# A change to a kernel

A Trainium2 kernel in raw Bass. Each change is traced through the code before it is run; then its result is given, and at the end why.

## The inputs

The reference program's inputs, by name, type and shape:

~~~text
x: float32 [128, 32, 512]
cond_128: float32 [128, 128]
fside_S_0: float32 [32]
L0_cond_W0: float32 [128, 128]
L0_cond_b0: float32 [128]
L0_cond_W1: float32 [128, 128]
L0_cond_b1: float32 [128]
L0_cond_W2: float32 [128, 8]
L0_cond_b2: float32 [8]
L0_cond_weight: float32 [8, 32, 32, 1]
L0_cond_bias_k: float32 [8, 32]
L0_attn_Wq: float32 [512, 512]
L0_attn_Wk: float32 [512, 128]
L0_attn_Wv: float32 [512, 128]
L0_attn_Wo: float32 [512, 512]
L0_cond2_weight: float32 [32, 8, 9]
L0_cond2_c_weight: float32 [32, 128]
L0_ffn_base_W: float32 [512, 512]
L0_ffn_base_b: float32 [512]
L0_ffn_router_W: float32 [15, 512]
L0_ffn_router_b: float32 [15]
L0_ffn_A: float32 [8, 16, 512]
L0_ffn_B: float32 [8, 512, 16]
L0_ffn_expert_map: int32 [15]
~~~

## The kernel

This version passes the check below. Parts that the changes do not touch are left out, as marked.

~~~python
from contextlib import ExitStack
import numpy as np
import concourse.bass as bass
from concourse import mybir
F32 = mybir.dt.float32
F32R = mybir.dt.float32r
BF16 = mybir.dt.bfloat16
I32 = mybir.dt.int32
ALU = mybir.AluOpType
ACT = mybir.ActivationFunctionType
AX = mybir.AxisListType
P = 128
B = 128
S = 32
D = 512
NB = P // S
G = B // NB
HD = 16
HALF = HD // 2
NKV = 8
NQ = 4
KC = D // P
PH = 4
TAPS = 9
PAD = 4
SHIFTS = 3
CG = 8
NE = 8
RANK = 16
NR = 2 * NE - 1
NAR = 256
LORA_SCALE = 2.0
NCOND = 8
VW = HD + 1
MASKED = -1e30
C_ID = 0
C_CAUSAL = C_ID + P
C_KV = C_CAUSAL + S
C_SEQ = C_KV + NKV
# ... lines 40 to 59 left out
def live(u):
    return not isinstance(u, int) or 0 <= u < G
def peeled(t, n):
    return isinstance(t, int) and t == n
# ... lines 64 to 66 left out
def build(nc, x, cond, fside, cW0, cb0, cW1, cb1, cW2, cb2, cweight, cbias, Wq, Wk, Wv, Wo,
          convw, convc, baseW, baseb, routerW, routerb, loraA, loraB, emap, const, out):
    with ExitStack() as ctx:
        def sb(name, shape, dt=F32):
            return ctx.enter_context(nc.sbuf_tensor(name, shape, dt))
        def sem(name):
            return ctx.enter_context(nc.semaphore(name))
        cst = sb("cst", [P, C_N])
        ident = cst[:, C_ID:C_ID + P]
        kvmask = cst[:, C_KV:C_KV + NKV]
        seqmask = cst[:, C_SEQ:C_SEQ + NB]
        ident16 = sb("ident16", [P, P], BF16)
        causal16 = sb("causal16", [P, D], BF16)
        wqkv_hi = sb("wqkv_hi", [P, KC, D + 2 * P], F32R)
        wqkv_lo = sb("wqkv_lo", [P, KC, D + 2 * P], F32R)
        wo_hi = sb("wo_hi", [P, NQ, D], F32R)
        wo_lo = sb("wo_lo", [P, NQ, D], F32R)
        base_hi = sb("base_hi", [P, PH, D], F32R)
        base_lo = sb("base_lo", [P, PH, D], F32R)
        ar_hi = sb("ar_hi", [P, PH, NAR], F32R)
        ar_lo = sb("ar_lo", [P, PH, NAR], F32R)
        lora_hi = sb("lora_hi", [P, D], F32R)
        lora_lo = sb("lora_lo", [P, D], F32R)
        mixw = sb("mixw", [P, G, NB, S])
        mixb = sb("mixb", [P, B * S])
        convb = sb("convb", [P, B * S])
        convW = sb("convW", [P, SHIFTS, PH, S])
        basebB = sb("basebB", [P, D])
        routerbB = sb("routerbB", [P, NR])
        emapB = sb("emapB", [P, NR], I32)
# ... lines 97 to 99 left out
        rawq = raw[:, 0:2048].rearrange("p (c n) -> p c n", c=KC)
        rawkv = raw[:, 2048:3072].rearrange("p (c n) -> p c n", c=KC)
        rawA = raw[:, 3072:3584]
        rawB = raw[:, 3584:4096].rearrange("p (j e r) -> p j e r", e=NE, j=PH)
        rawR = raw[:, 4096:4608]
        sx = raw[:, 0:1024]
        pr = raw[:, 1024:2048]
        prT = raw[:, 2048:3072].rearrange("p (k n) -> p k n", k=NKV)
        raw2 = sb("raw2", [P, 4 * D])
        rawo = raw2[:, :].rearrange("p (g n) -> p g n", g=NQ)
        on = raw2[:, 0:D].rearrange("p (b n) -> p b n", b=NB)
        x1 = raw2[:, D:2 * D].rearrange("p (j n) -> p j n", j=PH)
        x1b = raw2[:, 2 * D:3 * D].rearrange("p (j n) -> p j n", j=PH)
        outS = raw2[:, 3 * D:4 * D]
# ... lines 114 to 125 stand in the diff
        cW2S = sb("cW2S", [P, NCOND])
        cb0S = sb("cb0S", [P, 1])
        cb1S = sb("cb1S", [P, 1])
        cb2B = sb("cb2B", [P, NCOND])
# ... lines 130 to 140 stand in the diff
        cvS = sb("cvS", [S, CG * TAPS])
        cvT = sb("cvT", [P, TAPS, S])
        warm = sb("warm", [P, 1])
        xm = sb("xm", [P, D])
        xr = sb("xr", [P, D])
        ys = sb("ys", [P, D])
        y_hi = sb("y_hi", [P, D], F32R)
        y_lo = sb("y_lo", [P, D], F32R)
# ... lines 149 to 158 left out
        x1ph = sb("x1ph", [P, NB, P + 2])
# ... lines 160 to 169 left out
        rest = sb("rest", [P, NR])
        sel = sb("sel", [P, NR])
        selE = sb("selE", [P, NE, NR])
# ... lines 173 to 176 left out
        mixb_dram = nc.dram_tensor("mixb_dram", [B, S], F32, kind="Internal").ap()
        convb_dram = nc.dram_tensor("convb_dram", [B, S], F32, kind="Internal").ap()
# ... lines 179 to 185 stand in the diff
        mixb_in2, wq_lo_pool, pads_sb, q_ps = sem("mixb_in2"), sem("wq_lo_pool"), sem("pads_sb"), sem("q_ps")
        h1_ps, h1_sb, h2_ps, h2_sb = sem("h1_ps"), sem("h1_sb"), sem("h2_ps"), sem("h2_sb")
        lg_ps, aM, aE, aZ, att_sb = sem("lg_ps"), sem("aM"), sem("aE"), sem("aZ"), sem("att_sb")
        attT_ps, attT_sb = sem("attT_ps"), sem("attT_sb")
        ctx_ps, ctx_sb, aggb_ps, aggb_sb = sem("ctx_ps"), sem("ctx_sb"), sem("aggb_ps"), sem("aggb_sb")
# ... lines 191 to 198 stand in the diff
        wqkv_hi_sb, wqkv_lo_sb, wo_hi_sb, wo_lo_sb = sem("wqkv_hi_sb"), sem("wqkv_lo_sb"), sem("wo_hi_sb"), sem("wo_lo_sb")
        emapF_sb, prep_sb = sem("emapF_sb"), sem("prep_sb")
        xm_in, xr_in, out_st = sem("xm_in"), sem("xr_in"), sem("out_st")
        ph_act, ph_dve = sem("ph_act"), sem("ph_dve")
        y_ps, ys_sb, y_hi_sb, y_lo_sb = sem("y_ps"), sem("ys_sb"), sem("y_hi_sb"), sem("y_lo_sb")
        qkv_ps, rope_t, qk_sb, vm_sb = sem("qkv_ps"), sem("rope_t"), sem("qk_sb"), sem("vm_sb")
        qT_ps, qT_sb, kT_sb = sem("qT_ps"), sem("qT_sb"), sem("kT_sb")
        s_ps, mx_sb, sx_sb, p_sb = sem("s_ps"), sem("mx_sb"), sem("sx_sb"), sem("p_sb")
        pT_ps, pT_sb, o_ps, rz_sb, on_sb = sem("pT_ps"), sem("pT_sb"), sem("o_ps"), sem("rz_sb"), sem("on_sb")
# ... lines 208 to 214 left out
        x_g = x.rearrange("(g b) s d -> g (b s) d", b=NB)
        out_g = out.rearrange("(g b) s d -> g (b s) d", b=NB)
        def group(ap, u):
            return ap[bass.ds(u, 1), :, :].rearrange("a p n -> (a p) n")
# ... lines 219 to 225 left out
        def by_phase(copy, phases):
            for j in phases:
                for b in range(NB):
                    last = copy(x1ph[S * j:S * (j + 1), b, 1:P + 1], x1[S * b:S * (b + 1), j, :])
# ... lines 230 to 232 left out
        def _(sp):
            sp.dma_start(condS[:, :], cond).then_inc(ld["cond"], 16)
            sp.dma_start(cst[:, :], const).then_inc(ld["const"], 16)
            sp.dma_start(cW0S[:, :], cW0).then_inc(ld["cW0"], 16)
            sp.dma_start(cb0S[:, :], cb0.rearrange("(p a) -> p a", a=1)).then_inc(ld["cb0"], 16)
            sp.dma_start(cbiasS[:, :], cbias).then_inc(ld["cbias"], 16)
            sp.dma_start(cvS[:, :], convw.rearrange("o i k -> o (i k)")).then_inc(ld["convw"], 16)
            sp.dma_start(ccS[:, :], convc).then_inc(ld["cc"], 16)
# ... lines 241 to 276 stand in the diff
                    wait(sp, x1_sb, t - 1)
                    sp.dma_start(xr[:, :], group(x_g, t - 1)).then_inc(xr_in, 16)
# ... lines 279 to 285 stand in the diff
                steps(t)
            with sp.Fori(3, G - 2) as t:
# ... lines 288 to 292 left out
        def _(pe):
            mm = nc.tensor.matmul
            def product(dst, left, right):
                n = 0
                for c in range(len(left)):
                    (lh, ll), (rh, rl) = left[c], right[c]
                    for a, b in ((lh, rh), (lh, rl), (ll, rh)):
                        last = mm(dst, a, b, start=(n == 0), stop=(n == 3 * len(left) - 1))
                        n += 1
                return last
            pe.wait_ge(ld["const"], 16)
            pe.wait_ge(ld["cond"], 16)
            nc.tensor.transpose(ps[:, 0, 0:P], condS[:, :], ident).then_inc(cT_ps, 1)
            pe.wait_ge(cT_sb, 1)
            pe.wait_ge(ld["cW0"], 16)
            mm(ps[:, 1, 0:P], cW0S[:, :], condT[:, :], start=True, stop=True).then_inc(h1_ps, 1)
# ... lines 309 to 330 stand in the diff
                for k in range(TAPS):
                    last = nc.tensor.transpose(ps[:, 7, (TAPS - 1 - k) * S:(TAPS - k) * S],
                                               cvR[:, k, :, :].rearrange("o c i -> o (c i)"),
                                               cst[0:S, C_ID:C_ID + S])
# ... lines 335 to 354 stand in the diff
                                               rawR[0:NR, :].rearrange("o (p j) -> o j p", j=PH)[:, j, :],
                                               cst[0:NR, C_ID:C_ID + NR])
                    if j % 2:
# ... lines 358 to 366 stand in the diff
                pe.wait_ge(xm_in, 16 * (u + 1))
                wait(pe, out_sb, u - 2)
                for c in range(KC):
                    last = mm(ps[:, 6, c * P:(c + 1) * P], xm[:, c * P:(c + 1) * P],
                              mixw[:, bass.ds(u, 1), :, :].rearrange("p a b o -> p (a b o)"),
                              start=True, stop=True)
                last.then_inc(y_ps, 1)
            def qkv(t):
                pe.wait_ge(y_hi_sb, t + 1)
                pe.wait_ge(y_lo_sb, t + 1)
                wait(pe, sx_sb, 2 * t)
# ... lines 378 to 390 stand in the diff
            def project(u):
                pe.wait_ge(oT_hi_sb, u + 1)
                pe.wait_ge(oT_lo_sb, u + 1)
                o = [tuple(w[:, g, :, :].rearrange("p b q -> p (b q)") for w in (oT_hi, oT_lo)) for g in range(NQ)]
                product(ps[:, 4, :], o, [(wo_hi[:, g, :], wo_lo[:, g, :]) for g in range(NQ)]).then_inc(wo_ps, 1)
            def transpose_qk(t):
                pe.wait_ge(qk_sb, t + 1)
                for g in range(NQ):
# ... lines 399 to 403 left out
            def base(u):
# ... lines 405 to 435 left out
            def transpose_p(t):
                pe.wait_ge(p_sb, 2 * (t + 1))
                for k in range(NKV):
                    last = nc.tensor.transpose(ps[:, 2 + k // 4, (k % 4) * P:(k % 4 + 1) * P], pr[:, k * P:(k + 1) * P], ident)
                    if k % 4 == 3:
                        last.then_inc(pT_ps, 1)
            def values(t):
                wait(pe, zs_sb, t)
                for k in range(NKV):
                    if k % 4 == 0:
                        pe.wait_ge(pT_sb, 2 * t + 1 + k // 4)
                    last = mm(ps[:, 4 + k // 4, (k % 4) * NB * VW:(k % 4 + 1) * NB * VW], prT[:, k, :],
# ... lines 448 to 455 left out
            def transpose_o(t):
                pe.wait_ge(on_sb, t + 1)
                wait(pe, ys_sb, t + 2 if live(t + 1) else 0)
                for b in range(NB):
                    last = nc.tensor.transpose(ps[:, 6, b * P:(b + 1) * P], on[:, b, :], ident)
                last.then_inc(oT_ps, 1)
            def steps(t):
                if live(t):
# ... lines 464 to 470 stand in the diff
                if live(t - 1):
# ... lines 472 to 487 stand in the diff
                    conv(t - 1)
# ... lines 489 to 503 stand in the diff
                    heads(t - 1)
                if live(t):
# ... lines 506 to 508 left out
        def _(act):
            act.dma_start(cW1S[:, :], cW1).then_inc(ld["cW1"], 16)
# ... lines 511 to 516 stand in the diff
            act.wait_ge(warm_sb, 1)
            nc.scalar.activation(warm[:, :], warm[:, :], ACT.Gelu)
            act.wait_ge(h1_ps, 1)
            act.wait_ge(ld["cb0"], 16)
# ... lines 521 to 537 stand in the diff
                    copy(wo_hi[:, g, :].rearrange("p (j n) -> p j n", j=PH),
                         rawo[:, g, :].rearrange("p (n j) -> p j n", j=PH)).then_inc(wo_hi_sb, 1)
# ... lines 540 to 549 stand in the diff
                    act.wait_ge(pads_sb, 1)
                    copy(ar_hi[:, 2 * h:2 * h + 2, 0:P + NR],
                         ps[:, 4 + h, :].rearrange("p (c n) -> p c n", c=2)[:, :, 0:P + NR]).then_inc(ar_hi_sb, 1)
            def steps(t):
                if live(t - 1):
                    act.wait_ge(oT_ps, t)
                    copy(oT_hi[:, :, :, :], ps[:, 6, :].rearrange("p (b g q) -> p g b q", b=NB, g=NQ)).then_inc(oT_hi_sb, 1)
# ... lines 557 to 585 stand in the diff
                        copy(prT[:, 4 * h:4 * h + 4, :].rearrange("p k n -> p (k n)"), ps[:, 2 + h, :]).then_inc(pT_sb, 1)
                if live(t - 1):
                    act.wait_ge(zs_sb, t)
                    copy(z_hi[:, :, :].rearrange("p j n -> p (j n)"), zs).then_inc(z_hi_sb, 1)
# ... lines 590 to 595 stand in the diff
            iterate(act, steps)
        @block.gpsimd
        def _(pool):
# ... lines 599 to 628 stand in the diff
                    nc.gpsimd.tensor_tensor(wo_lo[:, g, :].rearrange("p (j n) -> p j n", j=PH),
                                            rawo[:, g, :].rearrange("p (n j) -> p j n", j=PH),
# ... lines 631 to 648 stand in the diff
                    wait(pool, out_sb, t - 1)
                    nc.gpsimd.tensor_tensor(x1b, x1, basebB[:, :].rearrange("p (n j) -> p j n", j=PH),
                                            ALU.add).then_inc(x1b_sb, 1)
            iterate(pool, steps)
        @block.vector
        def _(dve):
            v = nc.vector
            def minus(dst, value, hi):
                return v.tensor_tensor(dst, value, hi.bitcast(F32), ALU.subtract)
            v.memset(warm[:, :], 0.0).then_inc(warm_sb, 1)
            dve.wait_ge(cT_ps, 1)
            v.tensor_copy(condT[:, :], ps[:, 0, 0:P]).then_inc(cT_sb, 1)
            v.tensor_copy(ident16[:, :], ident)
# ... lines 662 to 667 stand in the diff
            dve.wait_ge(cc_ps, 1)
            v.tensor_copy(ccT[:, :], ps[:, 3, 0:S]).then_inc(cc_sb, 1)
            dve.wait_ge(ctx_ps, 1)
            dve.wait_ge(ld["fside"], 16)
# ... lines 672 to 699 stand in the diff
                                cst[:, C_CONV:C_CONV + S].unsqueeze(1).broadcast_to([P, TAPS, S]), ALU.mult).then_inc(cv_sb, 1)
                dve.wait_ge(cv_sb, 1)
                dve.wait_ge(pads_sb, 1)
                for j in range(PH):
                    for s in range(SHIFTS):
                        at = TAPS - 1 - (PH * (s - 1) + j + PAD)
                        lo, hi = max(0, -at), min(PH, TAPS - at)
                        v.tensor_copy(convW[S * j:S * (j + 1), s, lo:hi, :], cvT[S * j:S * (j + 1), at + lo:at + hi, :])
# ... lines 708 to 714 stand in the diff
                dve.wait_ge(emapF_sb, 1)
                v.tensor_tensor(selE[:, :, :], emapF[:, :].unsqueeze(1).broadcast_to([P, NE, NR]),
                                cst[:, C_E:C_E + NE].unsqueeze(2).broadcast_to([P, NE, NR]), ALU.is_equal).then_inc(emapF_sb, 1)
                dve.wait_ge(emapF_sb, 2)
# ... lines 719 to 725 stand in the diff
                    last = minus(ar_lo[:, 2 * h:2 * h + 2, 0:P + NR],
                                 ps[:, 4 + h, :].rearrange("p (c n) -> p c n", c=2)[:, :, 0:P + NR],
                                 ar_hi[:, 2 * h:2 * h + 2, 0:P + NR])
                last.then_inc(prep_sb, 1)
                dve.wait_ge(ld["routerbB"], 16)
            def route(u):
                dve.wait_ge(ar_sb, u + 1)
                v.tensor_tensor(lg[:, :], arS[:, P:P + NR], routerbB[:, :], ALU.add).then_inc(lg_sb, 1)
# ... lines 734 to 786 left out
            def normalize(t):
                o5 = ps[:, 4:6, 0:4 * NB * VW].rearrange("p a (k b c) -> p a k b c", k=4, b=NB)
                for a in range(2):
# ... lines 790 to 792 left out
                    last = v.tensor_tensor(on.rearrange("p b (k d) -> p k b d", d=HD)[:, 4 * a:4 * a + 4, :, :],
# ... lines 794 to 796 left out
            def steps(t):
                if live(t - 1):
                    dve.wait_ge(oT_ps, t)
                    dve.wait_ge(oT_hi_sb, t)
                    minus(oT_lo[:, :, :, :], ps[:, 6, :].rearrange("p (b g q) -> p g b q", b=NB, g=NQ),
# ... lines 802 to 804 left out
                if live(t):
# ... lines 806 to 814 stand in the diff
                    wait(dve, x1b_sb, t - 1)
                    v.tensor_tensor(x1, ps[:, 4, :].rearrange("p (j n) -> p j n", j=PH),
# ... lines 817 to 825 stand in the diff
                if live(t - 2):
                    dve.wait_ge(hwT_hi_sb, t - 1)
                    minus(hwT_lo[:, :], ps[:, 7, 0:P], hwT_hi[:, :]).then_inc(hwT_lo_sb, 1)
# ... lines 829 to 836 stand in the diff
                    wait(dve, out_st, 16 * (t - 2))
                    v.tensor_tensor(outS.rearrange("p (n j) -> p j n", j=PH),
                                    ps[:, 6, :].rearrange("p (j n) -> p j n", j=PH), x1b, ALU.add).then_inc(out_sb, 1)
                if peeled(t, 1):
                    dve.wait_ge(convb_in, 16)
                if live(t - 1):
                    dve.wait_ge(z_ps, t)
                    v.tensor_tensor(zs.rearrange("p (j n) -> p j n", j=PH), ps[:, 5, :].rearrange("p (j n) -> p j n", j=PH),
# ... lines 845 to 853 stand in the diff
                    v.tensor_tensor(ys[:, :].rearrange("p (c n) -> p c n", c=KC), ps[:, 6, :].rearrange("p (c n) -> p c n", c=KC),
# ... lines 855 to 863 stand in the diff
_INS = ["x", "cond_128", "fside_S_0", "L0_cond_W0", "L0_cond_b0", "L0_cond_W1", "L0_cond_b1", "L0_cond_W2",
# ... lines 865 to 881 left out
~~~

## The check

Each version is built for the chip and then run in the instruction-level simulator with its race detector on. The run must end, and the outputs must be finite and agree with the reference within bounds. A version can fail by a data race, a semaphore race, a deadlock, NaN or inf, wrong values, a read of memory that it has not written, or a refusal by the build. The simulator fills memory that was never written with NaN and refuses most reads of bytes that still belong to an earlier tile.

## Change 1, to the kernel above

~~~diff
--- before.py
+++ after.py
@@ -114,12 +114,19 @@
         raw3 = sb("raw3", [P, 4 * D])
         rawbase = raw3[:, :].rearrange("p (j n) -> p j n", j=PH)
         zs = raw3[:, 0:D]
-        aggS = raw3[:, 0:S * S].rearrange("p (i o) -> p i o", i=S)
-        cwI = raw2[0:NCOND, 0:S * S].rearrange("k (i o) -> k i o", i=S)
+        aggS = convb[:, 0:S * S].rearrange("p (i o) -> p i o", i=S)
+        cwI = convb[0:NCOND, S * S:2 * S * S].rearrange("k (i o) -> k i o", i=S)
+        cwL = convb[:, 2 * S * S:2 * S * S + 2 * S].rearrange("p (h i) -> p h i", h=2)
+        cwB = convb[:, 2 * S * S + 2 * S:2 * S * S + 2 * S + 2 * P].rearrange("p (h b i) -> p h b i", h=2, b=NB)
+        weighed = convb[:, 3 * S * S:3 * S * S + S * NCOND].rearrange("p (k o) -> p k o", k=NCOND)
+        biasR = convb[0:NCOND, 3 * S * S + 512:3 * S * S + 512 + P]
+        ones8 = convb[0:NCOND, 3 * S * S + 768:3 * S * S + 768 + P]
+        mix0 = convb[:, 3 * S * S + 900:3 * S * S + 900 + S]
         network = sb("network", [P, D + P])
         condS, cW0S, cW1S, h1, h2 = (network[:, P * n:P * n + P] for n in range(5))
         t1 = network[:, :]
         t2 = sb("t2", [P, D + P])
+        h2r = t2[:, 0:P]
         condT = sb("condT", [P, P])
         ccS = sb("ccS", [S, P])
         ccT = sb("ccT", [P, S])
@@ -130,11 +137,12 @@
         cbiasS = sb("cbiasS", [NCOND, S])
         cwS = sb("cwS", [NCOND, S, S])
         fsideB = sb("fsideB", [P, S])
-        att = sb("att", [P, NCOND])
-        attE = sb("attE", [P, NCOND])
-        attM = sb("attM", [P, 1])
-        attZ = sb("attZ", [P, 1])
-        attR = sb("attR", [P, 1])
+        att2 = sb("att2", [P, 2, NCOND])
+        attE2 = sb("attE2", [P, 2, NCOND])
+        attM2 = sb("attM2", [P, 2])
+        attZ2 = sb("attZ2", [P, 2])
+        attR2 = sb("attR2", [P, 2])
+        att, attE, attR = att2[:, 1, :], attE2[:, 1, :], attR2[:, 1:2]
         attT = sb("attT", [NCOND, P])
         aggb = sb("aggb", [P, S])
         ctxb = sb("ctxb", [P, S])
@@ -179,7 +187,7 @@
         mixw_dram = nc.dram_tensor("mixw_dram", [B, S, S], F32, kind="Internal").ap()
         bank = [ctx.enter_context(nc.psum_tensor(f"bank{i}", [P, 512], F32)) for i in range(0)]
         ps = ctx.enter_context(nc.psum_tensor("ps", [P, 8, 512], F32))
-        names = ("const cond cc fside cW0 cW1 cW2 cb0 cb1 cb2 cbias cw wq wkv wo base A B R convw basebB "
+        names = ("const cond cc fside cW0 cW1 cW2 cb0 cb1 cb2 cbias cw cwL wq0 wq1 wq2 wq3 wkv wo base A B R convw basebB "
                  "routerbB emap").split()
         ld = {n: sem("ld_" + n) for n in names}
         cT_ps, cT_sb, cc_ps, cc_sb = sem("cT_ps"), sem("cT_sb"), sem("cc_ps"), sem("cc_sb")
@@ -191,8 +199,10 @@
         ctx_dram, aggb_dram, mixb_in, convb_in = sem("ctx_dram"), sem("aggb_dram"), sem("mixb_in"), sem("convb_in")
         cwI_sb, cvR_sb, cv_ps, cv_sb = sem("cwI_sb"), sem("cvR_sb"), sem("cv_ps"), sem("cv_sb")
         warm_sb, aggw_ps, aggw_act, aggw_dve = sem("warm_sb"), sem("aggw_ps"), sem("aggw_act"), sem("aggw_dve")
-        mixw_zero, mixw_out1, mixw_out, mixw_in1 = sem("mixw_zero"), sem("mixw_out1"), sem("mixw_out"), sem("mixw_in1")
+        mixw_zero, mixw_out1, mixw_out, mixw0_sb = sem("mixw_zero"), sem("mixw_out1"), sem("mixw_out"), sem("mixw0_sb")
         mixw_in2, mixw_in = sem("mixw_in2"), sem("mixw_in")
+        cwB_sb, cwR_ps, attE0, weighed_sb, mix0_sb = sem("cwB_sb"), sem("cwR_ps"), sem("attE0"), sem("weighed_sb"), sem("mix0_sb")
+        biasR_sb, ones_sb, mixb0_ps = sem("biasR_sb"), sem("ones_sb"), sem("mixb0_ps")
         baseT_ps, arT_ps, loraT_ps = sem("baseT_ps"), sem("arT_ps"), sem("loraT_ps")
         base_hi_sb, base_lo_sb = sem("base_hi_sb"), sem("base_lo_sb")
         ar_hi_sb, ar_lo_sb, lora_hi_sb, lora_lo_sb = sem("ar_hi_sb"), sem("ar_lo_sb"), sem("lora_hi_sb"), sem("lora_lo_sb")
@@ -241,36 +251,45 @@
             sp.dma_start(fsideB[:, :], fside.partition_broadcast(P)).then_inc(ld["fside"], 16)
             sp.wait_ge(ld["cW1"], 16)
             sp.wait_ge(ld["cb1"], 16)
-            sp.dma_start(rawq, Wq.rearrange("(c p) n -> p c n", p=P)).then_inc(ld["wq"], 16)
+            sp.dma_start(xm[:, :], group(x_g, 0)).then_inc(xm_in, 16)
+            for c in range(KC):
+                sp.dma_start(rawq[:, c, :], Wq[c * P:(c + 1) * P, :]).then_inc(ld[f"wq{c}"], 16)
             sp.dma_start(rawkv[:, :, 0:P], Wk.rearrange("(c p) n -> p c n", p=P)).then_inc(ld["wkv"], 16)
             sp.dma_start(rawkv[:, :, P:2 * P], Wv.rearrange("(c p) n -> p c n", p=P)).then_inc(ld["wkv"], 16)
-            sp.dma_start(xm[:, :], group(x_g, 0)).then_inc(xm_in, 16)
+            for j in range(PH):
+                sp.dma_start(rawB[:, j, :, :], loraB.rearrange("e (p j) r -> j p e r", j=PH)[j]).then_inc(ld["B"], 16)
+            sp.dma_start(rawA, loraA.rearrange("e r l -> (e r) l")).then_inc(ld["A"], 16)
+            sp.dma_start(rawR[0:NR, :], routerW).then_inc(ld["R"], 16)
             sp.wait_ge(aggb_sb, 1)
             sp.dma_start(mixb_dram, aggb[:, :]).then_inc(aggb_dram, 16)
-            sp.wait_ge(mixw_zero, 1)
-            sp.wait_ge(aggw_act, 1)
-            sp.wait_ge(aggw_dve, 1)
-            for b in range(NB):
-                sp.dma_start(mixw[S * b:S * (b + 1), 0, b, :], aggS[b:b + 1, :, :]
-                             ).then_inc(mixw_in1, 16)
+            for k in range(NKV):
+                sp.dma_start(rawo[HD * k:HD * (k + 1), :, :],
+                             Wo.rearrange("(k g d) n -> k d g n", k=NKV, g=NQ)[k]).then_inc(ld["wo"], 16)
             def load_mixw(lo, hi, done):
                 for b in range(NB):
                     sp.dma_start(mixw[S * b:S * (b + 1), lo:hi, b, :],
                                  mixw_dram.rearrange("(g b) i o -> b i g o", b=NB)[b, :, lo:hi, :]).then_inc(done, 16)
             mixb_row = mixb_dram.rearrange("b s -> (b s)")
+            sp.wait_ge(y_ps, 1)
+            sp.dma_start(xm[:, :], group(x_g, 1)).then_inc(xm_in, 16)
+            sp.wait_ge(mixw_zero, 1)
+            sp.wait_ge(aggw_act, 1)
+            sp.wait_ge(aggw_dve, 1)
+            sp.dma_start(mixw_dram[NB:4 * NB, :, :], aggS[NB:4 * NB, :, :]).then_inc(mixw_out1, 16)
             sp.wait_ge(aggb_dram, 16)
-            sp.dma_start(mixb[:, 0:P], mixb_row[0:P].partition_broadcast(P)).then_inc(mixb_in, 16)
-            sp.dma_start(mixw_dram[NB:4 * NB, :, :], aggS[NB:4 * NB, :, :]).then_inc(mixw_out1, 16)
-            sp.dma_start(mixw_dram[4 * NB:B, :, :], aggS[4 * NB:B, :, :]).then_inc(mixw_out, 16)
+            sp.dma_start(mixb[:, P:4 * P], mixb_row[P:4 * P].partition_broadcast(P)).then_inc(mixb_in, 16)
             sp.wait_ge(mixw_out1, 16)
             load_mixw(1, 4, mixw_in2)
-            sp.wait_ge(mixw_out, 16)
+            sp.dma_start(rawbase, baseW.rearrange("(p j) l -> p j l", j=PH)).then_inc(ld["base"], 16)
+            sp.dma_start(mixw_dram[4 * NB:B, :, :], aggS[4 * NB:B, :, :]).then_inc(mixw_out, 16)
             sp.wait_ge(ctx_sb, 1)
             sp.dma_start(convb_dram, ctxb[:, :]).then_inc(ctx_dram, 16)
-            sp.dma_start(rawbase, baseW.rearrange("(p j) l -> p j l", j=PH)).then_inc(ld["base"], 16)
+            sp.wait_ge(mixw_out, 16)
             load_mixw(4, G, mixw_in)
-            sp.dma_start(mixb[:, P:], mixb_row[P:].partition_broadcast(P)).then_inc(mixb_in2, 16)
+            sp.dma_start(mixb[:, 4 * P:], mixb_row[4 * P:].partition_broadcast(P)).then_inc(mixb_in2, 16)
             sp.wait_ge(ctx_dram, 16)
+            sp.wait_ge(mixw0_sb, 1)
+            sp.wait_ge(mixb0_ps, 1)
             sp.dma_start(convb[:, :], convb_dram.rearrange("b s -> (b s)").partition_broadcast(P)).then_inc(convb_in, 16)
             def steps(t):
                 if live(t - 1):
@@ -279,7 +298,7 @@
                 if live(t - 2):
                     wait(sp, out_sb, t - 1)
                     sp.dma_start(group(out_g, t - 2), outS).then_inc(out_st, 16)
-                if live(t + 1) and live(t + 2):
+                if live(t + 1) and live(t + 2) and not peeled(t, -1):
                     wait(sp, y_ps, t + 2)
                     sp.dma_start(xm[:, :], group(x_g, t + 2)).then_inc(xm_in, 16)
             for t in range(-1, 3):
@@ -309,22 +328,32 @@
             pe.wait_ge(ld["cW1"], 16)
             pe.wait_ge(h1_sb, 1)
             mm(ps[:, 1, 0:P], cW1S[:, :], h1[:, :], start=True, stop=True).then_inc(h2_ps, 1)
+            pe.wait_ge(cwB_sb, 1)
+            for h in range(2):
+                last = mm(ps[:, 6, h * P:(h + 1) * P], cwB[:, h, :, :].rearrange("p b i -> p (b i)"), ident,
+                          start=True, stop=True)
+            last.then_inc(cwR_ps, 1)
             pe.wait_ge(ld["cW2"], 16)
             pe.wait_ge(h2_sb, 1)
-            mm(ps[:, 1, 0:NCOND], h2[:, :], cW2S[:, :], start=True, stop=True).then_inc(lg_ps, 1)
+            mm(ps[:, 1, 0:NCOND], h2r, cW2S[:, :], start=True, stop=True)
+            mm(ps[:, 1, NCOND:2 * NCOND], h2[:, :], cW2S[:, :], start=True, stop=True).then_inc(lg_ps, 1)
             pe.wait_ge(ld["cc"], 16)
             nc.tensor.transpose(ps[:, 3, 0:S], ccS[:, :], cst[0:S, C_ID:C_ID + S]).then_inc(cc_ps, 1)
             pe.wait_ge(cc_sb, 1)
             mm(ps[:, 7, 0:S], condT[:, :], ccT[:, :], start=True, stop=True).then_inc(ctx_ps, 1)
             pe.wait_ge(att_sb, 1)
-            nc.tensor.transpose(ps[0:NCOND, 0, 0:P], att[:, :], ident).then_inc(attT_ps, 1)
+            nc.tensor.transpose(ps[0:NCOND, 0, 0:P], att, ident).then_inc(attT_ps, 1)
             pe.wait_ge(attT_sb, 1)
             pe.wait_ge(ld["cbias"], 16)
             mm(ps[:, 2, 0:S], attT[:, :], cbiasS[:, :], start=True, stop=True).then_inc(aggb_ps, 1)
-            pe.wait_ge(cwI_sb, 1)
-            for h in range(2):
-                mm(ps[:, 4 + h, :], attT[:, :], cwI[:, S // 2 * h:S // 2 * (h + 1), :].rearrange("k i o -> k (i o)"),
-                   start=True, stop=True).then_inc(aggw_ps, 1)
+            pe.wait_ge(biasR_sb, 1)
+            pe.wait_ge(ones_sb, 1)
+            mm(ps[:, 3, 0:P], ones8, biasR, start=True, stop=True).then_inc(mixb0_ps, 1)
+            def mixing_weights():
+                pe.wait_ge(cwI_sb, 1)
+                for h in range(2):
+                    mm(ps[:, 4 + h, :], attT[:, :], cwI[:, S // 2 * h:S // 2 * (h + 1), :].rearrange("k i o -> k (i o)"),
+                       start=True, stop=True).then_inc(aggw_ps, 1)
             def prepare_conv():
                 pe.wait_ge(cvR_sb, 1)
                 pe.wait_ge(ctx_sb, 1)
@@ -335,20 +364,21 @@
                 last.then_inc(cv_ps, 1)
             def prepare_base(phases):
                 pe.wait_ge(ld["base"], 16)
+                pe.wait_ge(cv_sb, 1)
                 for j in phases:
                     if j >= 2:
                         pe.wait_ge(base_lo_sb, j - 1)
                     for jo in range(PH):
-                        last = nc.tensor.transpose(ps[:, 4 + j % 2, jo * P:(jo + 1) * P],
+                        last = nc.tensor.transpose(ps[:, 6 + j % 2, jo * P:(jo + 1) * P],
                                                    rawbase[:, jo, :].rearrange("o (p j) -> o j p", j=PH)[:, j, :],
                                                    ident)
                     last.then_inc(baseT_ps, 1)
             def prepare_ar():
                 pe.wait_ge(ld["A"], 16)
                 pe.wait_ge(ld["R"], 16)
+                pe.wait_ge(aggw_act, 1)
+                pe.wait_ge(aggw_dve, 1)
                 for j in range(PH):
-                    if j % 2 == 0:
-                        pe.wait_ge(base_lo_sb, 3 + j // 2)
                     at = ps[:, 4 + j // 2, :].rearrange("p (c n) -> p c n", c=2)[:, j % 2, :]
                     nc.tensor.transpose(at[:, 0:P], rawA.rearrange("o (p j) -> o j p", j=PH)[:, j, :], ident)
                     last = nc.tensor.transpose(at[:, P:P + NR],
@@ -358,9 +388,8 @@
                         last.then_inc(arT_ps, 1)
             def prepare_lora():
                 pe.wait_ge(ld["B"], 16 * PH)
-                pe.wait_ge(cv_sb, 1)
                 for j in range(PH):
-                    last = nc.tensor.transpose(ps[:, 7, j * P:(j + 1) * P],
+                    last = nc.tensor.transpose(ps[:, 6, j * P:(j + 1) * P],
                                                rawB[:, j, :, :].rearrange("p e r -> p (e r)"), ident)
                 last.then_inc(loraT_ps, 1)
             def mix(u):
@@ -378,13 +407,13 @@
                 y = [(y_hi[:, c * P:(c + 1) * P], y_lo[:, c * P:(c + 1) * P]) for c in range(KC)]
                 if peeled(t, 0):
                     pe.wait_ge(wqkv_hi_sb, KC)
-                    pe.wait_ge(wqkv_lo_sb, KC // 2)
-                    pe.wait_ge(wq_lo_pool, KC // 2)
+                    pe.wait_ge(wqkv_lo_sb, 2)
+                    pe.wait_ge(wq_lo_pool, 2)
                 product(ps[:, 0, :], y, [(wqkv_hi[:, c, 0:D], wqkv_lo[:, c, 0:D]) for c in range(KC)]
                         ).then_inc(q_ps, 1)
                 if peeled(t, 0):
                     pe.wait_ge(wqkv_hi_sb, KC + 1)
-                    pe.wait_ge(wqkv_lo_sb, KC // 2 + 1)
+                    pe.wait_ge(wq_lo_pool, 3)
                 product(ps[:, 1, 0:2 * P], y,
                         [(wqkv_hi[:, c, D:D + 2 * P], wqkv_lo[:, c, D:D + 2 * P]) for c in range(KC)]
                         ).then_inc(qkv_ps, 1)
@@ -464,7 +493,8 @@
                     qkv(t)
                 if peeled(t, 0):
                     prepare_conv()
-                    prepare_base((0, 1))
+                    prepare_lora()
+                    prepare_ar()
                 if peeled(t, 1):
                     pe.wait_ge(wo_hi_sb, NQ)
                     pe.wait_ge(wo_lo_sb, NQ)
@@ -472,16 +502,16 @@
                     project(t - 1)
                 if live(t):
                     transpose_qk(t)
-                if peeled(t, 0):
-                    prepare_base((2, 3))
-                    prepare_lora()
+                if peeled(t, 1):
+                    pe.wait_ge(prep_sb, 2)
+                    prepare_base((0, 1))
                 if live(t - 2):
                     base(t - 2)
                     transpose_hw(t - 2)
                 if live(t):
                     scores(t)
-                if peeled(t, 0):
-                    prepare_ar()
+                if peeled(t, 1):
+                    prepare_base((2, 3))
                 if live(t - 2):
                     lora(t - 2)
                 if live(t - 1):
@@ -489,15 +519,18 @@
                 if live(t):
                     transpose_p(t)
                 if peeled(t, -1):
-                    pe.wait_ge(mixw_in1, 16 * NB)
+                    pe.wait_ge(mixw0_sb, 1)
                 if peeled(t, 0):
                     pe.wait_ge(mixw_in2, 16 * NB)
+                    pe.wait_ge(prep_sb, 2)
+                if peeled(t, 1):
+                    pe.wait_ge(base_lo_sb, PH)
                 if peeled(t, 2):
                     pe.wait_ge(mixw_in, 16 * NB)
                 if live(t + 1):
                     mix(t + 1)
-                if peeled(t, 0):
-                    pe.wait_ge(prep_sb, 1)
+                if peeled(t, -1):
+                    mixing_weights()
                 if live(t):
                     values(t)
                 if live(t - 1):
@@ -511,6 +544,7 @@
             act.dma_start(cb1S[:, :], cb1.rearrange("(p a) -> p a", a=1)).then_inc(ld["cb1"], 16)
             act.dma_start(cW2S[:, :], cW2).then_inc(ld["cW2"], 16)
             act.dma_start(cb2B[:, :], cb2.partition_broadcast(P)).then_inc(ld["cb2"], 16)
+            act.dma_start(cwL, cweight.rearrange("(h k) o i a -> (k o) h (i a)", h=2)).then_inc(ld["cwL"], 16)
             act.dma_start(cwS[:, :, :], cweight.rearrange("k o i a -> k o (i a)")).then_inc(ld["cw"], 16)
             def copy(dst, src):
                 return nc.scalar.activation(dst, src, ACT.Copy)
@@ -521,17 +555,23 @@
             nc.scalar.activation(h1[:, :], ps[:, 1, 0:P], ACT.Gelu, bias=cb0S[:, :]).then_inc(h1_sb, 1)
             act.wait_ge(h2_ps, 1)
             act.wait_ge(ld["cb1"], 16)
+            nc.scalar.activation(h2r.rearrange("p (b i) -> p b i", b=NB), ps[:, 1, 0:NB].unsqueeze(2).broadcast_to([P, NB, S]),
+                                 ACT.Gelu, bias=cb1S[:, :])
             nc.scalar.activation(h2[:, :], ps[:, 1, 0:P], ACT.Gelu, bias=cb1S[:, :]).then_inc(h2_sb, 1)
             act.wait_ge(aM, 1)
-            nc.scalar.activation(attE[:, :], att[:, :], ACT.Exp, bias=attM[:, :], accum_out=attZ[:, :]).then_inc(aE, 1)
-            act.wait_ge(aggw_ps, 1)
-            copy(aggS[:, 0:S // 2, :].rearrange("p i o -> p (i o)"), ps[:, 4, :]).then_inc(aggw_act, 1)
-            act.wait_ge(ld["wq"], 16)
+            nc.scalar.activation(attE2[:, 0, :], att2[:, 0, :], ACT.Exp, bias=attM2[:, 0:1], accum_out=attZ2[:, 0:1]
+                                 ).then_inc(attE0, 1)
+            nc.scalar.activation(attE, att, ACT.Exp, bias=attM2[:, 1:2], accum_out=attZ2[:, 1:2]).then_inc(aE, 1)
             for c in range(KC):
+                act.wait_ge(ld[f"wq{c}"], 16)
                 copy(wqkv_hi[:, c, 0:D].rearrange("p (g k d) -> p g k d", g=NQ, k=NKV),
                      rawq[:, c, :].rearrange("p (k g d) -> p g k d", k=NKV, g=NQ)).then_inc(wqkv_hi_sb, 1)
-            act.wait_ge(ld["wkv"], 32)
-            copy(wqkv_hi[:, :, D:D + 2 * P], rawkv).then_inc(wqkv_hi_sb, 1)
+            def prepare_kv():
+                act.wait_ge(ld["wkv"], 32)
+                copy(wqkv_hi[:, :, D:D + 2 * P], rawkv).then_inc(wqkv_hi_sb, 1)
+            def keep_mixing_weights():
+                act.wait_ge(aggw_ps, 1)
+                copy(aggS[:, 0:S // 2, :].rearrange("p i o -> p (i o)"), ps[:, 4, :]).then_inc(aggw_act, 1)
             def prepare_wo():
                 act.wait_ge(ld["wo"], 16 * NKV)
                 for g in range(NQ):
@@ -540,10 +580,10 @@
             def prepare_base(phases):
                 for j in phases:
                     act.wait_ge(baseT_ps, j + 1)
-                    copy(base_hi[:, j, :], ps[:, 4 + j % 2, :]).then_inc(base_hi_sb, 1)
+                    copy(base_hi[:, j, :], ps[:, 6 + j % 2, :]).then_inc(base_hi_sb, 1)
             def prepare_lora():
                 act.wait_ge(loraT_ps, 1)
-                copy(lora_hi[:, :], ps[:, 7, :]).then_inc(lora_hi_sb, 1)
+                copy(lora_hi[:, :], ps[:, 6, :]).then_inc(lora_hi_sb, 1)
             def prepare_ar():
                 for h in range(2):
                     act.wait_ge(arT_ps, h + 1)
@@ -557,29 +597,28 @@
                 if live(t - 2):
                     act.wait_ge(lgs_sb, t - 1)
                     nc.scalar.activation(ex[:, :], lgs[:, :], ACT.Exp).then_inc(ex_sb, 1)
-                if peeled(t, 0):
-                    prepare_wo()
-                    prepare_base((0, 1))
                 if live(t):
                     act.wait_ge(qT_ps, t + 1)
                     copy(qT, ps[:, 2, :].rearrange("p (g b q) -> p b g q", g=NQ, b=NB)).then_inc(qT_sb, 1)
+                if peeled(t, 0):
+                    prepare_lora()
+                    prepare_ar()
+                if peeled(t, 1):
+                    prepare_base((0, 1))
                 if live(t - 1):
                     act.wait_ge(x1_sb, t)
                     by_phase(copy, (1, 3)).then_inc(ph_act, 1)
                 if live(t - 2):
                     act.wait_ge(hwT_ps, t - 1)
                     copy(hwT_hi[:, :], ps[:, 7, 0:P]).then_inc(hwT_hi_sb, 1)
-                if peeled(t, 0):
+                if peeled(t, 1):
                     prepare_base((2, 3))
-                    prepare_lora()
                 if live(t):
                     for h in range(2):
                         act.wait_ge(sx_sb, 2 * t + 1 + h)
                         nc.scalar.activation(pr.rearrange("p (k b m) -> p b k m", k=NKV, b=NB)[:, 2 * h:2 * h + 2, :, :],
                                              sx.rearrange("p (b k m) -> p b k m", b=NB, k=NKV)[:, 2 * h:2 * h + 2, :, :],
                                              ACT.Exp, scale=HD ** -0.5).then_inc(p_sb, 1)
-                if peeled(t, 0):
-                    prepare_ar()
                 if live(t):
                     for h in range(2):
                         act.wait_ge(pT_ps, 2 * t + 1 + h)
@@ -590,6 +629,11 @@
                 if live(t + 1):
                     act.wait_ge(ys_sb, t + 2)
                     copy(y_hi[:, :], ys[:, :]).then_inc(y_hi_sb, 1)
+                if peeled(t, -1):
+                    prepare_kv()
+                    keep_mixing_weights()
+                if peeled(t, 0):
+                    prepare_wo()
                 if live(t - 1):
                     act.wait_ge(ar_ps, t)
                     copy(arS[:, :], ps[:, 7, 0:NAR]).then_inc(ar_sb, 1)
@@ -599,30 +643,25 @@
             nc.gpsimd.memset(mixw[:, :, :, :], 0.0).then_inc(mixw_zero, 1)
             pool.wait_ge(ld["cw"], 16)
             nc.gpsimd.tensor_copy(cwI, cwS[:, :, :].rearrange("k o i -> k i o")).then_inc(cwI_sb, 1)
-            nc.gpsimd.memset(x1ph[:, :, :], 0.0)
-            nc.gpsimd.memset(ar_hi[:, :, P + NR:NAR].bitcast(F32), 0.0)
-            nc.gpsimd.memset(ar_lo[:, :, P + NR:NAR].bitcast(F32), 0.0)
-            nc.gpsimd.memset(convW[:, :, :, :], 0.0).then_inc(pads_sb, 1)
-            pool.wait_ge(ld["wq"], 16)
-            pool.wait_ge(ld["wkv"], 32)
-            pool.wait_ge(aggw_ps, 2)
-            for c in range(KC // 2, KC):
+            nc.gpsimd.memset(ones8, 1.0).then_inc(ones_sb, 1)
+            pool.dma_start(emapB[:, :], emap.partition_broadcast(P)).then_inc(ld["emap"], 16)
+            pool.dma_start(routerbB[:, :], routerb.partition_broadcast(P)).then_inc(ld["routerbB"], 16)
+            pool.dma_start(basebB[:, :], baseb.partition_broadcast(P)).then_inc(ld["basebB"], 16)
+            for c in (1, 3):
+                pool.wait_ge(ld[f"wq{c}"], 16)
                 pool.wait_ge(wqkv_hi_sb, c + 1)
                 nc.gpsimd.tensor_tensor(wqkv_lo[:, c, 0:D].rearrange("p (g k d) -> p g k d", g=NQ, k=NKV),
                                         rawq[:, c, :].rearrange("p (k g d) -> p g k d", k=NKV, g=NQ),
                                         wqkv_hi[:, c, 0:D].rearrange("p (g k d) -> p g k d", g=NQ, k=NKV).bitcast(F32),
                                         ALU.subtract).then_inc(wq_lo_pool, 1)
-            pool.wait_ge(mixw_in1, 16 * NB)
-            for k in range(NKV):
-                pool.dma_start(rawo[HD * k:HD * (k + 1), :, :],
-                               Wo.rearrange("(k g d) n -> k d g n", k=NKV, g=NQ)[k]).then_inc(ld["wo"], 16)
-            pool.dma_start(rawA, loraA.rearrange("e r l -> (e r) l")).then_inc(ld["A"], 16)
-            pool.dma_start(rawR[0:NR, :], routerW).then_inc(ld["R"], 16)
-            for j in range(PH):
-                pool.dma_start(rawB[:, j, :, :], loraB.rearrange("e (p j) r -> j p e r", j=PH)[j]).then_inc(ld["B"], 16)
-            pool.dma_start(emapB[:, :], emap.partition_broadcast(P)).then_inc(ld["emap"], 16)
-            pool.dma_start(routerbB[:, :], routerb.partition_broadcast(P)).then_inc(ld["routerbB"], 16)
-            pool.dma_start(basebB[:, :], baseb.partition_broadcast(P)).then_inc(ld["basebB"], 16)
+            pool.wait_ge(ld["wkv"], 32)
+            pool.wait_ge(wqkv_hi_sb, KC + 1)
+            nc.gpsimd.tensor_tensor(wqkv_lo[:, :, D:D + 2 * P], rawkv, wqkv_hi[:, :, D:D + 2 * P].bitcast(F32),
+                                    ALU.subtract).then_inc(wq_lo_pool, 1)
+            nc.gpsimd.memset(x1ph[:, :, :], 0.0)
+            nc.gpsimd.memset(ar_hi[:, :, P + NR:NAR].bitcast(F32), 0.0)
+            nc.gpsimd.memset(ar_lo[:, :, P + NR:NAR].bitcast(F32), 0.0)
+            nc.gpsimd.memset(convW[:, :, :, :], 0.0).then_inc(pads_sb, 1)
             def prepare_wo():
                 for g in range(NQ):
                     pool.wait_ge(wo_hi_sb, g + 1)
@@ -631,18 +670,18 @@
                                             wo_hi[:, g, :].rearrange("p (j n) -> p j n", j=PH).bitcast(F32),
                                             ALU.subtract).then_inc(wo_lo_sb, 1)
             def steps(t):
-                if peeled(t, 0):
-                    prepare_wo()
                 if live(t - 1):
                     pool.wait_ge(zs_sb, t)
                     pool.wait_ge(z_hi_sb, t)
                     nc.gpsimd.tensor_tensor(z_lo[:, :, :].rearrange("p j n -> p (j n)"), zs,
                                             z_hi[:, :, :].rearrange("p j n -> p (j n)").bitcast(F32),
                                             ALU.subtract).then_inc(z_lo_sb, 1)
-                if live(t + 1):
+                if live(t + 1) and not peeled(t, -1):
                     pool.wait_ge(y_hi_sb, t + 2)
                     nc.gpsimd.tensor_tensor(y_lo[:, :], ys[:, :], y_hi[:, :].bitcast(F32),
                                             ALU.subtract).then_inc(y_lo_sb, 1)
+                if peeled(t, 0):
+                    prepare_wo()
                 if live(t - 1):
                     pool.wait_ge(x1_sb, t)
                     pool.wait_ge(ld["basebB"], 16)
@@ -662,6 +701,8 @@
             v.tensor_copy(causal16[:, :].rearrange("p (k m) -> p k m", m=S),
                           cst[:, C_CAUSAL:C_CAUSAL + S].unsqueeze(1).broadcast_to([P, D // S, S]))
             v.tensor_copy(vm[:, :, :, HD], seqmask.unsqueeze(1).broadcast_to([P, NKV, NB]))
+            dve.wait_ge(ld["cwL"], 16)
+            v.tensor_copy(cwB, cwL.unsqueeze(2).broadcast_to([P, 2, NB, S])).then_inc(cwB_sb, 1)
             dve.wait_ge(ld["convw"], 16)
             v.tensor_copy(cvR, cvS[:, :].rearrange("o (i k) -> o k i", i=CG).unsqueeze(2).broadcast_to([S, TAPS, P // CG, CG])
                           ).then_inc(cvR_sb, 1)
@@ -672,28 +713,46 @@
             v.tensor_tensor(ctxb[:, :], ps[:, 7, 0:S], fsideB[:, :], ALU.add).then_inc(ctx_sb, 1)
             dve.wait_ge(lg_ps, 1)
             dve.wait_ge(ld["cb2"], 16)
-            v.tensor_tensor(att[:, :], ps[:, 1, 0:NCOND], cb2B[:, :], ALU.add).then_inc(aZ, 1)
+            v.tensor_tensor(att2[:, :, :], ps[:, 1, 0:2 * NCOND].rearrange("p (a k) -> p a k", a=2),
+                            cb2B[:, :].unsqueeze(1).broadcast_to([P, 2, NCOND]), ALU.add).then_inc(aZ, 1)
             dve.wait_ge(aZ, 1)
-            v.tensor_reduce(attM[:, :], att[:, :], AX.X, ALU.max, negate=True).then_inc(aM, 1)
+            v.tensor_reduce(attM2[:, :], att2[:, :, :], AX.X, ALU.max, negate=True).then_inc(aM, 1)
+            dve.wait_ge(attE0, 1)
+            dve.wait_ge(cwR_ps, 1)
+            v.tensor_tensor(weighed, ps[:, 6, 0:S * NCOND].rearrange("p (k o) -> p k o", k=NCOND),
+                            attE2[:, 0, :].unsqueeze(2).broadcast_to([P, NCOND, S]), ALU.mult).then_inc(weighed_sb, 1)
+            v.reciprocal(attR2[:, 0:1], attZ2[:, 0:1])
             dve.wait_ge(aE, 1)
-            v.reciprocal(attR[:, :], attZ[:, :]).then_inc(aZ, 1)
+            v.reciprocal(attR, attZ2[:, 1:2]).then_inc(aZ, 1)
+            dve.wait_ge(weighed_sb, 1)
+            v.tensor_reduce(mix0, weighed.rearrange("p k o -> p o k"), AX.X, ALU.add).then_inc(mix0_sb, 1)
             dve.wait_ge(aZ, 2)
-            v.tensor_scalar(att[:, :], attE[:, :], attR[:, :], None, ALU.mult).then_inc(att_sb, 1)
+            v.tensor_scalar(att, attE, attR, None, ALU.mult).then_inc(att_sb, 1)
+            dve.wait_ge(mix0_sb, 1)
+            dve.wait_ge(mixw_zero, 1)
+            v.scalar_tensor_tensor(mixw[:, 0, :, :], mix0.unsqueeze(1).broadcast_to([P, NB, S]), attR2[:, 0:1],
+                                   seqmask.unsqueeze(2).broadcast_to([P, NB, S]), ALU.mult, ALU.mult).then_inc(mixw0_sb, 1)
             dve.wait_ge(attT_ps, 1)
             v.tensor_copy(attT[:, :], ps[0:NCOND, 0, 0:P]).then_inc(attT_sb, 1)
+            dve.wait_ge(attT_sb, 1)
+            v.tensor_tensor(biasR.rearrange("k (b o) -> k b o", b=NB), attT[:, 0:NB].unsqueeze(2).broadcast_to([NCOND, NB, S]),
+                            cbiasS[:, :].unsqueeze(1).broadcast_to([NCOND, NB, S]), ALU.mult).then_inc(biasR_sb, 1)
             dve.wait_ge(aggb_ps, 1)
             v.tensor_copy(aggb[:, :], ps[:, 2, 0:S]).then_inc(aggb_sb, 1)
-            dve.wait_ge(aggw_ps, 2)
-            v.tensor_copy(aggS[:, S // 2:S, :].rearrange("p i o -> p (i o)"), ps[:, 5, :]).then_inc(aggw_dve, 1)
-            def prepare_qkv():
-                for c in range(KC // 2):
-                    dve.wait_ge(wqkv_hi_sb, c + 1)
-                    minus(wqkv_lo[:, c, 0:D].rearrange("p (g k d) -> p g k d", g=NQ, k=NKV),
-                          rawq[:, c, :].rearrange("p (k g d) -> p g k d", k=NKV, g=NQ),
-                          wqkv_hi[:, c, 0:D].rearrange("p (g k d) -> p g k d", g=NQ, k=NKV)).then_inc(wqkv_lo_sb, 1)
-            def prepare_kv():
-                dve.wait_ge(wqkv_hi_sb, KC + 1)
-                minus(wqkv_lo[:, :, D:D + 2 * P], rawkv, wqkv_hi[:, :, D:D + 2 * P]).then_inc(wqkv_lo_sb, 1)
+            dve.wait_ge(mixb0_ps, 1)
+            v.tensor_copy(mixb[:, 0:P], ps[:, 3, 0:P])
+            def prepare_q(c):
+                dve.wait_ge(ld[f"wq{c}"], 16)
+                dve.wait_ge(wqkv_hi_sb, c + 1)
+                minus(wqkv_lo[:, c, 0:D].rearrange("p (g k d) -> p g k d", g=NQ, k=NKV),
+                      rawq[:, c, :].rearrange("p (k g d) -> p g k d", k=NKV, g=NQ),
+                      wqkv_hi[:, c, 0:D].rearrange("p (g k d) -> p g k d", g=NQ, k=NKV)).then_inc(wqkv_lo_sb, 1)
+            def first_y_lo():
+                dve.wait_ge(y_hi_sb, 1)
+                minus(y_lo[:, :], ys[:, :], y_hi[:, :]).then_inc(y_lo_sb, 1)
+            def keep_mixing_weights():
+                dve.wait_ge(aggw_ps, 2)
+                v.tensor_copy(aggS[:, S // 2:S, :].rearrange("p i o -> p (i o)"), ps[:, 5, :]).then_inc(aggw_dve, 1)
             def prepare_conv():
                 dve.wait_ge(cv_ps, 1)
                 v.tensor_tensor(cvT[:, :, :], ps[:, 7, 0:TAPS * S].rearrange("p (k o) -> p k o", k=TAPS),
@@ -708,7 +767,7 @@
             def prepare_base(phases):
                 for j in phases:
                     dve.wait_ge(base_hi_sb, j + 1)
-                    minus(base_lo[:, j, :], ps[:, 4 + j % 2, :], base_hi[:, j, :]).then_inc(base_lo_sb, 1)
+                    minus(base_lo[:, j, :], ps[:, 6 + j % 2, :], base_hi[:, j, :]).then_inc(base_lo_sb, 1)
             def prepare_experts():
                 dve.wait_ge(ld["emap"], 16)
                 v.tensor_copy(emapF[:, :], emapB[:, :]).then_inc(emapF_sb, 1)
@@ -719,7 +778,7 @@
                 v.tensor_scalar(expert[:, :, :], selE[:, :, :], LORA_SCALE, None, ALU.mult).then_inc(emapF_sb, 1)
             def prepare_lora():
                 dve.wait_ge(lora_hi_sb, 1)
-                minus(lora_lo[:, :], ps[:, 7, :], lora_hi[:, :])
+                minus(lora_lo[:, :], ps[:, 6, :], lora_hi[:, :]).then_inc(prep_sb, 1)
             def prepare_ar():
                 for h in range(2):
                     dve.wait_ge(ar_hi_sb, h + 1)
@@ -806,9 +865,6 @@
                     rope(t)
                 if live(t - 2):
                     route2(t - 2)
-                if peeled(t, 0):
-                    prepare_conv()
-                    prepare_base((0, 1))
                 if live(t - 1):
                     dve.wait_ge(wo_ps, t)
                     dve.wait_ge(xr_in, 16 * t)
@@ -817,9 +873,8 @@
                                     xr[:, :].rearrange("p (n j) -> p j n", j=PH), ALU.add).then_inc(x1_sb, 1)
                 if live(t):
                     keys(t)
-                if peeled(t, 0):
-                    prepare_base((2, 3))
-                    prepare_lora()
+                if peeled(t, 1):
+                    prepare_base((0, 1))
                 if live(t - 1):
                     dve.wait_ge(x1_sb, t)
                     by_phase(v.tensor_copy, (0, 2)).then_inc(ph_dve, 1)
@@ -829,8 +884,12 @@
                 if live(t):
                     softmax(t)
                 if peeled(t, 0):
+                    prepare_lora()
                     prepare_ar()
+                    prepare_conv()
                     prepare_experts()
+                if peeled(t, 1):
+                    prepare_base((2, 3))
                 if live(t - 2):
                     dve.wait_ge(ffn_ps, t - 1)
                     dve.wait_ge(x1b_sb, t - 1)
@@ -845,9 +904,10 @@
                                     convb[:, bass.ds((t - 1) * P, P)].unsqueeze(1).broadcast_to([P, PH, P]),
                                     ALU.add).then_inc(zs_sb, 1)
                 if peeled(t, -1):
-                    prepare_qkv()
+                    prepare_q(0)
+                if peeled(t, 0):
                     dve.wait_ge(mixb_in, 16)
-                if peeled(t, 0):
+                if peeled(t, 2):
                     dve.wait_ge(mixb_in2, 16)
                 if live(t + 1):
                     dve.wait_ge(y_ps, t + 2)
@@ -855,9 +915,11 @@
                                     mixb[:, bass.ds((t + 1) * P, P)].unsqueeze(1).broadcast_to([P, KC, P]),
                                     ALU.add).then_inc(ys_sb, 1)
                 if peeled(t, -1):
-                    prepare_kv()
+                    prepare_q(2)
+                    first_y_lo()
+                    keep_mixing_weights()
                 if peeled(t, 0):
-                    dve.wait_ge(wo_lo_sb, NQ)
+                    dve.wait_ge(wo_lo_sb, 1)
                 if live(t):
                     normalize(t)
             iterate(dve, steps)
~~~

### Trace

**Step 1. The diff, hunk by hunk.**
- 114: `aggS`, `cwI`, `cwL`, `cwB`, `weighed`, `biasR`, `ones8`, `mix0` become slices of `convb`; `h2r` is `t2[:, 0:P]`.
- 130: doubled attention buffers `att2`, `attE2`, `attM2`, `attZ2`, `attR2`.
- 179/191: new semaphores; `wq` splits into four; `mixw_in1` goes.
- 241/279 (SP): loads reordered, group 0 weights no longer go through DMA, `convb` load gains two waits, `xm` group 1 is issued early.
- 309 to 378 (PE): identity matmuls into bank 6, two logit matmuls in bank 1, `mixb0` in bank 3, base transposes in banks 6/7, lora in bank 6, ar in 4/5.
- 378 to 489 (PE): new wait counts and a new order of preparation.
- 511 to 590 (ACT): `h2r`, two Exps, per-chunk `wq`, preparations moved.
- 599/631 (Pool): loads moved to SP, kv low part added, `prepare_wo` later.
- 662 to 855 (DVE): `cwB`, `weighed`, `mix0`, `mixw` group 0, `biasR`, `mixb[:, 0:P]`, preparations moved.

**Step 2. Do the slices of `convb` overlap?** Its width is 4096. `aggS` 0:1024, `cwI` 1024:2048, `cwL` 2048:2112, `cwB` 2112:2368, `weighed` 3072:3328, `biasR` 3584:3712, `ones8` 3840:3968, `mix0` 3972:4004. They are disjoint and inside.

**Step 3. Can the `convb` load overwrite live scratch?** SP waits `aggw_act` and `aggw_dve`, which follow the reads of `cwI`. It waits `mixw_out1` and `mixw_out`, which end the reads of `aggS`. `mixw0_sb` follows `weighed`, `mix0` and, through `cwR_ps`, `cwB` and `cwL`. `mixb0_ps` follows `biasR` and `ones8`. The last two waits close it.

**Step 4. Is group 0's mixing weight right?** `h2r` column 32b+i is the Gelu of column b, so row 32b+i of the first logits belongs to sample b. `cwB[:, h]` as stationary operand with `ident` gives row (b i), column (k o), in bank 6 at 128h+32k+o. Multiplying by `attE2[:, 0, k]`, summing k, scaling by `attR2[:, 0:1]` and `seqmask` gives the block form. Values agree. The first reciprocal has no increment, but the later one increments `aZ` to 2 and DVE waits for that.

**Step 5. Banks 1, 3, 6 in the preamble.** The bank 1 logits wait `h2_sb`, after both ACT reads. Bank 3 is rewritten only after `cc_sb`. Bank 6 is rewritten by `mix(0)` after `mixw0_sb`, which follows `weighed_sb`. No conflict.

**Step 6. Who orders each operand of `biasR`?** DVE runs:
`dve.wait_ge(attT_ps, 1)`, the copy to `attT`, `dve.wait_ge(attT_sb, 1)`, then `v.tensor_tensor(biasR..., attT..., cbiasS..., ALU.mult)`.
`attT` is covered. `cbiasS` is written by SP's `sp.dma_start(cbiasS[:, :], cbias).then_inc(ld["cbias"], 16)`. The printed DVE stream waits `cT_ps`, `cwL`, `convw`, `cc_ps`, `ctx_ps`, `fside`, `lg_ps`, `cb2`, `aZ`, `aM`'s successors, `mixw_zero`, `attT_ps`: never `ld["cbias"]`.

**Step 7. Is it implied through another engine?** The only printed waiter is PE: `pe.wait_ge(attT_sb, 1)` then `pe.wait_ge(ld["cbias"], 16)` then the `aggb_ps` matmul. The increment DVE relies on, `attT_ps`, comes from the transpose before that wait. Before the transpose PE waited `const`, `cond`, `cT_sb`, `cW0`, `cW1`, `h1_sb`, `cwB_sb`, `cW2`, `h2_sb`, `cc`, `cc_sb`, `att_sb`. ACT's chain has `cb0`, `cb1`, and SP waits only `cW1` and `cb1` there. None is a wait on `cbias` itself. DVE's `aggb_ps` wait, which would carry it, comes after `biasR`.

**Step 8. Does a later load on SP's queue cover it?** DVE waits `ld["convw"]` and `ld["fside"]`, issued after `cbias`. The Trainium skill's DMA page says completion is not FIFO per issuing engine and that only the full 16 means all data landed. So no wait on `ld["cbias"]` itself stands between the write of `cbiasS` and DVE's read. This is a suspect, even if the bytes usually arrive in time. The old code read `cbiasS` only on PE, after its wait.

**Step 9. `mixb[:, 0:P]`.** DVE writes `v.tensor_copy(mixb[:, 0:P], ps[:, 3, 0:P])` with no increment. At t=-1 it does `prepare_q(0)`, waits `y_ps` 1, and reads `mixb` columns 0:128 for `ys`. `y_ps` follows `mixw0_sb`, which precedes the copy, so no semaphore says that the copy finished. The Vector engine page says program order alone does not make a same-engine read-after-write safe, though one intervening op removed the stale read in measurement, and `prepare_q(0)` is one. A second, weaker suspect of the same kind.

**Step 10. QKV low parts.** Pool increments `wq_lo_pool` for c=1, 3, then kv: 3. DVE increments `wqkv_lo_sb` for c=0, 2: 2. PE waits 2, 2, then 3. Counts agree, and kv's `wqkv_hi_sb` 5 comes from ACT's `prepare_kv` at t=-1.

**Step 11. Deadlock at t=-1.** PE: `mix(0)`, then the mixing weights. DVE: `prepare_q(0)`, `ys`, `prepare_q(2)`, `first_y_lo`, then `aggw_ps` 2. ACT: `y_hi`, kv, then `aggw_ps` 1. SP waits `y_ps` 1, then `aggw_*`. `cwI` and `mixw_zero` are Pool's first work. All progress.

**Step 12. t=0 and t=1.** Lora goes to bank 6 after `y_hi_sb` 1 in `qkv`, and `mix(1)` waits `prep_sb` 2, one increment from lora and one from ar. Ar goes to banks 4/5 after `aggw_act` and `aggw_dve`. Base at t=1 waits `prep_sb` 2 and `cv_sb`; phases 2, 3 wait `base_lo_sb` 1, 2; `mix(2)` waits 4. `base(0)` first reads the weights at t=2. The banks of `scores` are left out and no guess is made.

**Step 13. `wo_lo_sb` 1 before `normalize(0)`.** `on` is `raw2[:, 0:512]`, exactly `rawo` g=0. Its low part is subtraction 1, whose operand waited for the high copy. `x1` at g=1 follows `wo_ps`, and PE waited NQ. The smaller count is enough. `zs` over `rawbase` follows `z_ps`, after all base transposes.

**Step 14. Weighing.** Arithmetic, counts and shapes hold. The fault met first is the unordered read of `cbiasS` by DVE, judged by the absence of a DVE wait on `ld["cbias"]`; the `mixb` read comes next. The forecast is that the race detector reports a data race in the preamble, at the `biasR` instruction.

Verdict before the run: it fails with a data race (chance of passing: 12 in 100).

### Result

The version failed with a data race.

~~~text
RaceCondition: Single-core race (core 0)
READ(mixb) without proper synchronization with prior op WRITE(mixb) which is DVE instruction #21, but this READ is only synchronized with DVE instructions through #19.
Prior Instruction I-1315 : DVE TensorCopy wait:S[mixb0_ps]>=1 out=[dt.float32@mixb_set:[[4096, 128], [1, 128]]] in=[dt.float32@ps_set+1536:[[4096, 128], [1, 128]]] 
Current Instruction I-1320 : DVE TensorTensor wait:S[y_ps]>=1 out=[dt.float32@ys_set:[[512, 128], [1, 512]]] in=[dt.float32@ps_set+3072:[[4096, 128], [1, 512]], dt.float32@mixb_set:[[4096, 128], [0, 4], [1, 128]]] op=AluOpType.add  update:S[ys_sb]++1
~~~

## Trying a fix

Step 9 found the reported fault. `WRITE(mixb)`, DVE #21 (I-1315), is the copy into `mixb[:, 0:P]`; the `READ(mixb)` of I-1320 is synchronized only through #19. A repair needs an increment on that copy and a DVE wait. Step 6's `cbiasS` read gets a wait too, on `ld["cbias"]`.

~~~diff
--- before.py
+++ after.py
@@ -204,4 +204,5 @@
         cwB_sb, cwR_ps, attE0, weighed_sb, mix0_sb = sem("cwB_sb"), sem("cwR_ps"), sem("attE0"), sem("weighed_sb"), sem("mix0_sb")
         biasR_sb, ones_sb, mixb0_ps = sem("biasR_sb"), sem("ones_sb"), sem("mixb0_ps")
+        mixb0_sb = sem("mixb0_sb")
         baseT_ps, arT_ps, loraT_ps = sem("baseT_ps"), sem("arT_ps"), sem("loraT_ps")
         base_hi_sb, base_lo_sb = sem("base_hi_sb"), sem("base_lo_sb")
@@ -736,4 +737,5 @@
             v.tensor_copy(attT[:, :], ps[0:NCOND, 0, 0:P]).then_inc(attT_sb, 1)
             dve.wait_ge(attT_sb, 1)
+            dve.wait_ge(ld["cbias"], 16)
             v.tensor_tensor(biasR.rearrange("k (b o) -> k b o", b=NB), attT[:, 0:NB].unsqueeze(2).broadcast_to([NCOND, NB, S]),
                             cbiasS[:, :].unsqueeze(1).broadcast_to([NCOND, NB, S]), ALU.mult).then_inc(biasR_sb, 1)
@@ -741,5 +743,5 @@
             v.tensor_copy(aggb[:, :], ps[:, 2, 0:S]).then_inc(aggb_sb, 1)
             dve.wait_ge(mixb0_ps, 1)
-            v.tensor_copy(mixb[:, 0:P], ps[:, 3, 0:P])
+            v.tensor_copy(mixb[:, 0:P], ps[:, 3, 0:P]).then_inc(mixb0_sb, 1)
             def prepare_q(c):
                 dve.wait_ge(ld[f"wq{c}"], 16)
@@ -906,4 +908,5 @@
                 if peeled(t, -1):
                     prepare_q(0)
+                    dve.wait_ge(mixb0_sb, 1)
                 if peeled(t, 0):
                     dve.wait_ge(mixb_in, 16)
~~~

The copy's completion now reaches DVE before the first `ys` addition, and `biasR` waits for the full count of the `cbiasS` load. Neither wait can close a cycle: the copy comes earlier in DVE's own stream, and the load on SP depends on nothing from DVE. One more semaphore is needed, and the total partly rests on left-out lines. The larger risk is a second race behind the first, in the moved preparations; the printed counts there agree. Chance of passing: 83 in 100.

The patched version passed the check.

The pass confirms that the ordered copy clears the reported race and that no other fault appears in this check. The patched version was not run on a chip. The new increment and wait cure the fault and keep the change whole, since `prepare_q(0)` still runs before the wait. The increment need not sit on the copy itself, as the try says: an increment of a later DVE instruction covers it too, as `aZ` covers the first reciprocal in step 4. The wait on `ld["cbias"]` was not tested alone, so no run proves that the check needed it.

## Why change 1 failed

The rule, from the message and the Trainium skill's Vector engine page, is that DVE's program order does not make a read after a write safe. Before the change a DMA filled these columns, and `dve.wait_ge(mixb_in, 16)` stood before the `ys` add at t = -1. Harm on a chip is unclear: stale reads were measured between consecutive operations and none with one intervening operation, and `prepare_q(0)` puts one there.

The trace in hindsight. The verdict, a data race, was right, but its leading place was not the reported one. Step 9 holds the cause, yet calls it "A second, weaker suspect".

Step 14, "The fault met first is the unordered read of `cbiasS` by DVE", is contradicted by the run: the message names `mixb`, and `biasR` stands earlier in DVE's stream. Why the detector did not report that read is not shown. The patched version waits for the load's own full count all the same.

The pass agrees with steps 10 to 13 on counts and progress. What they leave to the banks of `scores` rests on left-out lines.

To carry over. When a change replaces a DMA load and its wait with a copy on the engine that reads the result, check that an explicit drain stands between the two, or that the reader waits for an increment that comes only after the copy has finished, on the copy itself or on a later compute instruction of that in-order engine. Find the last same-engine instruction that each cross-engine wait really covers.
